# A change to a kernel

A Trainium2 kernel in raw Bass. Each change is traced through the code before it is run; then its result is given, and at the end why.

## The inputs

From the reference program:

~~~python
kernel_name = 'mk_seq_postln_d1_jaxref_r4_6ea376'
~~~

The reference program's inputs, by name, type and shape:

~~~text
L0_attn_x: float32 [1, 4096, 256]
L0_attn_Wqkv_w: float32 [256, 256]
L0_attn_Wqkv_b: float32 [256]
L0_attn_U: float32 [16, 32]
L0_attn_Wo_w: float32 [256, 256]
L0_ffn_w1_w: float32 [1024, 256]
L0_ffn_w1_s: float32 [1024]
L0_ffn_w2_w: float32 [1024, 256]
L0_ffn_w2_s: float32 [1024]
L0_ffn_h1_w: float32 [1024, 1024]
L0_ffn_h1_s: float32 [1024]
L0_ffn_h2_w: float32 [1024, 1024]
L0_ffn_h2_s: float32 [1024]
L0_ffn_w3_w: float32 [256, 1024]
L0_ffn_w3_s: float32 [256]
~~~

## The kernel

This version passes the check below. Parts that the changes do not touch are left out, as marked.

~~~python
from contextlib import ExitStack
import numpy as np
import concourse.bass as bass
from concourse import mybir
F32, F32R, BF16, I32 = mybir.dt.float32, mybir.dt.float32r, mybir.dt.bfloat16, mybir.dt.int32
ALU = mybir.AluOpType
ACT = mybir.ActivationFunctionType
AX = mybir.AxisListType
P = 128
N, D, H = 4096, 256, 16
DK = D // H
HALF = DK // 2
NT = N // P
QW = 512
NQ = N // QW
TQ = QW // P
HT = NT // H
KT = N // P
DC = D // P
# ... lines 20 to 22 left out
BL = 4
NBLK = H // BL
KQ = 8
KEYS = KQ * P
QPB = KT // KQ
PAIRS = 2 * KT
NB_ALL = NQ * NBLK
SLOTS = 3
RING = 6
ROUND = 1.5 * 2.0 ** 23
EPS = 1e-5
YS = 2
XB, FB = 3, 4
WCHUNKS = (2 * DC * HID + 2 * HC * HID + HC * D) // QW
SUM_LOW, SUM_HIGH = 1e-26, 1e37
# ... lines 38 to 61 stand in the diff
    def did(self, ins):
        ins.then_inc(self.sem, 1)
        self.n += 1
    def settle(self):
        self.eng.wait_ge(self.sem, self.base + self.n)
def postln_block(nc, a, out):
    ctx = ExitStack()
    with ctx:
        def sb(name, shape, dt):
            return ctx.enter_context(nc.sbuf_tensor(name, shape, dt))
        def sem(name):
            return ctx.enter_context(nc.semaphore(name))
        KSD = nc.dram_tensor("KSD", (H, 2 * DK + 1, N), F32).ap()
        QSD = nc.dram_tensor("QSD", (H, 2 * DK + 2, N), F32).ap()
# ... lines 76 to 83 left out
        qTb = sb("qTb", [P, TQ * DC, P], BF16)
        sm = sb("sm", [P, 8, H], F32)
# ... lines 86 to 89 left out
        same = sb("same", [P, QW], F32)
        flag = sb("flag", [1, 2], I32)
        epsc = sb("epsc", [P, 1], F32)
        def scope(*shapes):
            with ExitStack() as life:
                return [life.enter_context(nc.sbuf_tensor(*shape)) for shape in shapes]
        def weight_tiles(life, exact):
            dt, tag = (F32R, "r") if exact else (F32, "f")
            return [life.enter_context(nc.sbuf_tensor(name + tag, shape, dt)) for name, shape in (
                ("w12", [P, 2, DC, HID]), ("wh1", [P, HC, HID]), ("wh2", [P, HC, HID]), ("w3", [P, HC, D]))]
        def mlp_memory(exact, weights):
            dt, tag, parts = (F32R, "r", 2) if exact else (F32, "f", 1)
            xb, yb, qb2, SL, hf, a, b, x1 = scope(
# ... lines 103 to 105 left out
                ("SL" + tag, [P, 2, QW], F32),
                ("hf" + tag, [P, FB, QW], F32),
                ("hidden_a" + tag, [P, parts, HC, QW], dt),
                ("hidden_b" + tag, [P, parts, HC, QW], dt), ("x1T" + tag, [P, parts, DC, QW], dt))
# ... lines 110 to 112 left out
        with ExitStack() as life:
            weights = weight_tiles(life, True)
            PB, KSL, QSL, V17, accS, Y, LS, rl = scope(
                ("PB", [P, RING, 2 * QW], F32),
                ("KSL", [P, 2, 2, KEYS], F32R),
                ("QSL", [P, 2, 2, QW], F32R),
                ("V17", [P, NT, H, DK + 1], F32),
                ("accS", [P, QW], F32),
                ("Y", [P, YS, H, DK], F32),
                ("LS", [P, NB_ALL, H], F32),
                ("rl", [P, H], F32))
# ... lines 124 to 127 left out
        (TD, TP, xg, xq, qb, rq, rk, rkT, sqq, sqk, qhl, khl, sqr, kcr, rotq, rotk, bias, UTt, gblk, ones, nbk,
         kmp) = scope(
            ("TD", [P, 4 * QW], F32), ("TP", [P, 4 * QW], F32),
            ("xg", [P, 2, TQ, D], F32), ("xq", [P, TQ, D], F32), ("qb", [P, TQ, D], BF16),
            ("rq", [P, TQ, H, DK], F32), ("rk", [P, TQ, H, DK], F32), ("rkT", [P, 2, QW], F32),
            ("sqq", [P, 2, QW], F32R), ("sqk", [P, 2, QW], F32R),
            ("qhl", [P, 2, 2, QW], F32R), ("khl", [P, 2, 2, QW], F32R),
            ("sqr", [H, QW], F32R), ("kcr", [H, KEYS], F32R),
            ("rotq", [P, 2, NT, HALF], F32), ("rotk", [P, 2, HT * H * HALF], F32), ("bias", [P, D], F32),
            ("UTt", [2 * DK, P], F32), ("gblk", [P, P], F32), ("ones", [P, KEYS], F32),
            ("nbk", [P, 2, H], F32R), ("kmp", [H, 4 * H], F32))
        PS = ctx.enter_context(nc.psum_tensor("PS", [P, 8, QW], F32))
        ACC, MISC = PS[:, 6, :], PS[:, 7, :]
        MISCB = MISC.bitcast(BF16).rearrange("p (a b) -> p a b", b=P)
        W = TD[:, 0:1024].rearrange("p (w c d) -> p w c d", w=2, d=D)
        WA = TD[:, 1024:2048].rearrange("p (w c d) -> p w c d", w=2, d=D)
        WB = TP[:, 0:1024].rearrange("p (w c d) -> p w c d", w=2, d=D)
        WSG = TP[:, 1024:1536].bitcast(BF16).rearrange("p (w c d) -> p w c d", w=2, d=D)
        wc = [yq[:, :, :].rearrange("p i d -> p (i d)")[:, k * QW:(k + 1) * QW] for k in range(2)]
        wc16 = [qTb[:, 4 * k:4 * k + 4, :].rearrange("p a b -> p (a b)") for k in range(2)]
        consts_in, weights_in, x_in = sem("consts_in"), sem("weights_in"), [sem(f"x_in{k}") for k in range(2)]
# ... lines 149 to 155 stand in the diff
        q_out, k_out = [sem(f"q_out{g}") for g in range(NQ)], [sem(f"k_out{g}") for g in range(NQ)]
        qn_out, consts_out = [sem(f"qn_out{g}") for g in range(NQ)], [sem(f"consts_out{b}") for b in range(NBLK)]
        attended = sem("attended")
        y_back, x_back = sem("y_back"), sem("x_back")
        w_in = {e: [sem(f"w_in{k}_{e}") for k in range(4)] for e in (True, False)}
        w_count = {True: [16 * n for n in WPIECES], False: [16] * 4}
        wc_in, pool_step, weights_checked = [sem(f"wc_in{k}") for k in range(2)], sem("pool_step"), sem("weights_checked")
        stored = sem("stored")
        def attempt(tag, rows):
            at = {name: sem(f"{name}_{tag}") for name in (
                "scores_ready", "probs_ready", "probs_free", "acc_saved", "y_ready", "dve_step")}
            for name in ("k_in", "q_in", "y_out"):
                at[name] = [sem(f"{name}{k}_{tag}") for k in range(2)]
            at["rows"] = rows
            return at
        def wait_alone(eng, *waits):
            waits = [(sem, value if isinstance(value, int) else eng.to_reg(value)) for sem, value in waits]
            eng.wait_ge(consts_in, 16)
            for sem, value in waits:
                eng.wait_ge(sem, value)
        first, again = attempt("first", 3 * DK + 1), attempt("again", 3 * DK + 2)
        sums_checked, sums_T, flag_ready = sem("sums_checked"), sem("sums_T"), sem("flag_ready")
        m_in, m_done = sem("m_in"), sem("m_done")
        half_ready = [sem(f"half_ready{k}") for k in range(2)]
        half_used = [sem(f"half_used{k}") for k in range(2)]
        negmax_ready, negmaxT_ready, mrow_high, mrow_ready, mrow_out = (
            sem("negmax_ready"), sem("negmaxT_ready"), sem("mrow_high"), sem("mrow_ready"), sem("mrow_out"))
        final_ready = sem("final_ready")
        y_ready, yT_ready, yT_saved, o_ready = sem("y_ready"), sem("yT_ready"), sem("yT_saved"), sem("o_ready")
        var_ready, std_ready, x1_ready = sem("var_ready"), sem("std_ready"), sem("x1_ready")
        x1T_ready, x1T_saved = sem("x1T_ready"), sem("x1T_saved")
        l_ready = [sem(f"layer{k + 1}_ready") for k in range(4)]
        l_saved = [sem(f"layer{k + 1}_saved") for k in range(4)]
        l_read = [sem(f"layer{k + 1}_read") for k in range(3)]
        silu_saved, x1_split, dve_f = sem("silu_saved"), sem("x1_split"), sem("dve_f")
        oproj_bank = PS[:, 5:7, :].rearrange("p a (b d) -> p (a b) d", d=D)
        x1T_bank = PS[:, 5:7, :].rearrange("p a (b t) -> p (a b) t", t=P)
        out_bank = PS[:, 4:4 + TQ, 0:D]
        def maxima(v, s, m):
            s.did(v.tensor_scalar(m[:, 0, :], m[:, 0, :], 1e-6, None, ALU.max))
            s.settle()
            s.did(v.reciprocal(m[:, 1, :], m[:, 0, :]))
            s.did(v.tensor_scalar(m[:, 2, :], m[:, 0, :], 1.0 / 7.0, None, ALU.mult))
            s.settle()
        block = ctx.enter_context(nc.Block())
        K_DVE_F = {True: 50, False: 25}
        def keys_in(at, n0, q):
            b, k = divmod(q, QPB)
            if at is first:
                return b * 160 + (96 if k < 2 else 160)
            return n0 * (QPB * 32) + (q // 2 + 1) * 64
        def scores_pe(pe, at, n0, pair):
            unit, s = divmod(pair, 2)
            b, kt = divmod(unit, KT)
            q, k = divmod(b * KT + kt, KQ)
# ... lines 211 to 214 left out
            for e in range(2):
                r = slice(64 * e, 64 * e + at["rows"])
                ins = pe.matmul(PS[:, 2 * (pair % SLOTS) + e, :], KSL[r, q % 2, s, k * P:(k + 1) * P],
                                QSL[r, b % 2, s, :], start=True, stop=True, tile_position=(64 * e, 0))
            ins.then_inc(at["scores_ready"], 1)
        def sums_pe(pe, at, unit, hb):
            kt = unit % KT
            c, u = divmod(kt, HT)
            for i in range(BL):
                h = hb * BL + i
                ins = pe.matmul(ACC[i * VW:i * VW + DK + 1, :], V17[:, HT * h + u, c, :],
                                PB[:, (2 * unit + i // 2) % RING, (i % 2) * QW:(i % 2 + 1) * QW],
                                start=kt == 0, stop=kt == KT - 1, tile_position=(0, i * VW))
            ins.then_inc(at["probs_free"], 1)
        def attend_pe(pe, at, n0, blocks, one):
            units = blocks * KT
            for pair in range(SLOTS):
                scores_pe(pe, at, n0, pair)
            for unit in range(units):
                pe.wait_ge(at["probs_ready"], n0 * PAIRS + (2 * unit + 2 + one))
# ... lines 235 to 241 left out
        def attend_act(act, at, n0, blocks, one):
            for pair in range(2 * blocks * KT):
                act.wait_ge(at["scores_ready"], n0 * PAIRS + (pair + 1 + one))
                if pair >= RING or one:
                    act.wait_ge(at["probs_free"], n0 * KT + (max(0, (pair - RING) // 2 + 1) + one))
# ... lines 247 to 249 left out
        def attend_dve(v, at, n0, blocks, one):
            sums = accS[:, :].rearrange("p (b f) -> p b f", f=VW)
            for b in range(blocks):
                s = Steps(v, at["dve_step"], n0 * 2 + (2 * b + 2 * one))
                v.wait_ge(at["probs_free"], n0 * KT + (b * KT + KT + one))
# ... lines 255 to 259 left out
                s.did(v.tensor_copy(LS[:, bass.ds(n0 + b, 1), :].rearrange("p a i -> p (a i)"), sums[:, :, DK]))
                s.settle()
                if b >= YS or one:
                    v.wait_ge(at["y_out"][b % YS], n0 * 8 + (b // YS * 16 + one))
                v.tensor_tensor(Y[:, b % YS, :, :], sums[:, :, 0:DK], rl[:, :].unsqueeze(2).to_broadcast([P, H, DK]),
                                ALU.mult).then_inc(at["y_ready"], 1)
        y_rows = a["y"].rearrange("(n r) (q c) -> n (r q) c", n=NB_ALL, c=H * DK)
        def load_keys(sp, at, q):
            hb, k = divmod(q % (NBLK * QPB), QPB)
# ... lines 269 to 273 left out
        def load_consts(sp, at, q):
            hb = q // QPB % NBLK
# ... lines 276 to 279 left out
        def load_queries(sp, at, b, j):
            hb = b % NBLK
            qs = QSD.rearrange("(s e) r k -> e r s k", e=2)
            for e in range(2):
                for r0, r1, to in ((0, DK, 0), (0, at["rows"] - DK, DK)):
                    sp.dma_start(QSL[64 * e + to:64 * e + to + r1 - r0, b % 2, :, :].bitcast(F32),
                                 qs[e, r0:r1, 2 * hb:2 * hb + 2, bass.ds(j * QW, QW)]).then_inc(at["q_in"][b % 2], 16)
        def attend_sp(sp, at, n0, j0, blocks, one):
# ... lines 288 to 298 left out
            load_queries(sp, at, 0, j0)
            for q in range(blocks * QPB):
# ... lines 301 to 304 left out
                if q % QPB == 1:
                    if b > 0:
                        spill(b - 1)
                    if b + 1 < blocks:
                        load_queries(sp, at, b + 1, j0 + (b + 1) // NBLK)
            spill(blocks - 1)
        BANKS = (7, 0, 1, 2, 3, 4, 5)
        bank_number = {use: BANKS[use % len(BANKS)] if use < len(BEFORE) else 7 for use in USE.values()}
        bank_before = {use: max([k for k in range(use) if bank_number[k] == bank_number[use]], default=-1)
                       for use in USE.values()}
        def setup_pe(pe, what, i, g):
            use = USE[what, i, g]
            bank = PS[:, bank_number[use], :]
            if bank_before[use] >= 0:
                pe.wait_ge(setup_read, bank_before[use] + 1)
            if what == XT:
                pe.wait_ge(q_ready, g + 1)
                turned = bank.bitcast(BF16).rearrange("p (a b) -> p a b", b=P)
                for k in range(TQ):
                    for c in range(DC):
                        ins = pe.transpose(turned[:, k * DC + c, :], qb[:, k, c * P:(c + 1) * P], identb[:, :])
            elif what == PR:
                pe.wait_ge(qT_saved, g + 1)
                for k in range(2):
                    for c in range(DC):
                        ins = pe.matmul(bank[:, k * D:(k + 1) * D], qTb[:, (2 * i + k) * DC + c, :], sgn[:, 0, c, :],
                                        start=c == 0, stop=c == DC - 1)
            elif what in (KT_, QT_):
                src, ready = (rk, rk_ready) if what == KT_ else (rq, rq_ready)
                pe.wait_ge(ready, 2 * g + 2)
                for k in range(TQ):
# ... lines 336 to 342 stand in the diff
                pe.wait_ge(ready, g + 1)
                for half in range(2):
                    ins = pe.matmul(bank[0:H, :], nbk[:, half, :], src[:, half, :], start=half == 0, stop=half == 1)
            elif what == KM:
                pe.wait_ge(setup_read, USE[KN, 0, g] + 1)
# ... lines 348 to 353 stand in the diff
                    act.wait_ge(setup_full, USE[KN, 0, g - 1] + 1)
                act.activation(sqk[:, :, :], khl[:, 0, :, :].bitcast(F32), ACT.Abs).then_inc(k_abs, 1)
            if what == QT_ and i == 1:
                act.wait_ge(q_high, 2 * g + 2)
                if g:
                    act.wait_ge(setup_full, USE[QN, 0, g - 1] + 1)
                act.activation(sqq[:, :, :], qhl[:, 0, :, :].bitcast(F32), ACT.Abs).then_inc(q_abs, 1)
        def quantise(v, s, g):
            m = mx[:, g % 2, :, :]
            src = xg[:, g % 2, :, :]
            v.wait_ge(x_in[g % 2], 16 * (g // 2) + 16)
            s.did(v.tensor_reduce(m[:, 0, :], src, AX.X, ALU.max, apply_absolute_value=True))
            s.settle()
            maxima(v, s, m)
            for i in range(TQ):
                ins = v.tensor_scalar(xq[:, i, :], src[:, i, :], m[:, 1, i:i + 1], 7.0, ALU.mult, ALU.mult)
            ins.then_inc(x_used, 1)
            v.wait_ge(x_used, g + 1)
            if g:
                v.wait_ge(setup_full, USE[XT, 0, g - 1] + 1)
            v.tensor_scalar(qb[:, :, :], xq[:, :, :], ROUND, -ROUND, ALU.add, ALU.add).then_inc(q_ready, 1)
            v.wait_ge(q_ready, g + 1)
        def rotate_queries(v, s, g):
            t = [TD[:, k * QW:(k + 1) * QW].rearrange("p (i h f) -> p i h f", i=TQ, f=HALF) for k in range(4)]
            src = V17[:, g * TQ:(g + 1) * TQ, :, 0:DK]
            cos, sin = (rotq[:, k, g * TQ:(g + 1) * TQ, :].unsqueeze(2).to_broadcast([P, TQ, H, HALF]) for k in range(2))
            even, odd = src[:, :, :, 0:DK:2], src[:, :, :, 1:DK:2]
            if g:
                v.wait_ge(rq_ready, 2 * g)
            for k, (x, y) in enumerate(((even, cos), (odd, sin), (even, sin), (odd, cos))):
                s.did(v.tensor_tensor(t[k], x, y, ALU.mult))
            s.settle()
            if g:
# ... lines 387 to 405 stand in the diff
                ins.then_inc(setup_read, 1)
                if i == 1:
                    v.wait_ge(setup_read, use + 1)
                    v.tensor_tensor(V17[:, g * TQ:(g + 1) * TQ, :, 0:DK], xq[:, :, :].rearrange("p i (c f) -> p i c f", f=DK),
# ... lines 410 to 443 stand in the diff
                load_x(sp, g + 1)
            if what == KG and i == 1:
                sp.wait_ge(setup_read, USE[KG, 1, g] + 1)
                for p in range(2):
                    for half in range(2):
                        for u in range(2):
                            sp.dma_start(KSD[2 * g + u, (1 - p) * DK:(2 - p) * DK, half * (N // 2):(half + 1) * (N // 2)].rearrange(
                                "f (c k) -> c f k", c=8), khl[:, p, half, u * 256:(u + 1) * 256].bitcast(F32)).then_inc(k_out[g], 16)
            if what == QT_ and i == 1:
                sp.wait_ge(setup_read, USE[QT_, 1, g] + 1)
                for p in range(2):
                    for half in range(2):
                        sp.dma_start(QSD[8 * half:8 * half + 8, p * DK:(p + 1) * DK, g * QW:(g + 1) * QW],
                                     qhl[:, p, half, :].bitcast(F32)).then_inc(q_out[g], 16)
            if what == QN:
                sp.wait_ge(setup_read, USE[QN, 0, g] + 1)
                sp.dma_start(QSD[:, 2 * DK:2 * DK + 1, g * QW:(g + 1) * QW].rearrange("h a k -> (h a) k"),
                             sqr[:, :].bitcast(F32)).then_inc(qn_out[g], 16)
            if what == KM:
# ... lines 463 to 469 left out
        def first_pe(pe, at):
            units = NB_ALL * KT
            pe.wait_ge(setup_read, len(BEFORE))
            for pair in range(SLOTS):
                scores_pe(pe, at, 0, pair)
            for unit in range(units):
                pe.wait_ge(at["probs_ready"], 2 * unit + 2)
                for pair in (2 * unit + 3, 2 * unit + 4):
                    if pair < 2 * units:
                        scores_pe(pe, at, 0, pair)
                if unit in SETUP_AT:
                    setup_pe(pe, *SETUP_AT[unit])
                if unit % KT == 0:
                    pe.wait_ge(at["acc_saved"], unit // KT + 1)
                sums_pe(pe, at, unit, unit // KT % NBLK)
        def first_act(act, at):
            for pair in range(2 * NB_ALL * KT):
# ... lines 487 to 490 left out
                act.activation(PB[:, pair % RING, :], PS[:, slot:slot + 2, :].rearrange("p a b -> p (a b)"),
                               ACT.Exp).then_inc(at["probs_ready"], 1)
                if pair % 2 and (pair - 5) // 2 in SETUP_AT:
                    setup_act(act, *SETUP_AT[(pair - 5) // 2])
        def first_dve(v, s, at):
            for unit in range(SETUP_UNITS):
                if unit in SETUP_AT:
                    setup_dve(v, s, *SETUP_AT[unit])
                if unit % KT == KT - 1:
                    block_dve(v, at, unit // KT)
            for b in range(SETUP_UNITS // KT, NB_ALL):
                block_dve(v, at, b)
        def block_dve(v, at, b):
            sums = accS[:, :].rearrange("p (b f) -> p b f", f=VW)
            s = Steps(v, at["dve_step"], 2 * b)
            v.wait_ge(at["probs_free"], b * KT + KT)
# ... lines 507 to 510 left out
            s.did(v.reciprocal(rl[:, :], sums[:, :, DK]))
            s.did(v.tensor_copy(LS[:, b, :], sums[:, :, DK]))
            s.settle()
            if b >= YS:
                v.wait_ge(at["y_out"][b % YS], b // YS * 16)
            v.tensor_tensor(Y[:, b % YS, :, :], sums[:, :, 0:DK], rl[:, :].unsqueeze(2).to_broadcast([P, H, DK]),
                            ALU.mult).then_inc(at["y_ready"], 1)
        def first_sp(sp, at):
            for unit in range(NB_ALL * KT):
                if unit - 1 in SETUP_AT:
                    store_setup(sp, *SETUP_AT[unit - 1])
                if unit % KQ == KQ - 2:
                    q = unit // KQ + 2
                    if q < NB_ALL * QPB and q not in [QPB * b for b in KEYS_AT]:
                        sp.wait_ge(at["scores_ready"], (q - 1) * 2 * KQ)
                        load_keys(sp, at, q)
                        if q >= NBLK * QPB and q % QPB < 2:
                            load_consts(sp, at, q)
                for b in KEYS_AT:
                    if unit == KEYS_AT[b]:
                        sp.wait_ge(at["scores_ready"], (QPB * b - 1) * 2 * KQ)
                        for g in (2 * b, 2 * b + 1):
                            sp.wait_ge(k_out[g], 128)
                        load_keys(sp, at, QPB * b)
                    if unit == CONSTS_AT[b]:
                        sp.wait_ge(consts_out[b], 16)
                        load_consts(sp, at, QPB * b)
# ... lines 538 to 548 stand in the diff
            spill_first(sp, at, NB_ALL - 1)
        def spill_first(sp, at, b):
            sp.wait_ge(at["y_ready"], b + 1)
            sp.dma_start(y_rows[b], Y[:, b % YS, :, :].rearrange("p h f -> p (h f)")).then_inc(at["y_out"][b % YS], 16)
        rowmax = accS[:, 0:2 * NT].rearrange("p (t k) -> p t k", k=2)
        negmax = accS[:, 2 * NT:3 * NT]
        halves = [PS[:, 4 * k:4 * k + 4, :].rearrange("p a b -> p (a b)") for k in range(2)]
        def maxima_sp(sp):
            with sp.Fori(0, H) as h:
                wait_alone(sp, (m_done, h + 1))
                ks = KSD[bass.ds(h, 1)].rearrange("a r k -> (a r) k")
                qs = QSD[bass.ds(h, 1)].rearrange("a r k -> (a r) k")
                sp.dma_start(MK[0:2 * DK, :].bitcast(F32), ks[0:2 * DK, :]).then_inc(m_in, 16)
# ... lines 562 to 569 left out
        def maxima_pe(pe):
            pe.nop().then_inc(m_done, 1)
            for k in range(2):
                pe.nop().then_inc(half_used[k], 1)
            with pe.Fori(0, H) as h:
                pe.wait_ge(m_in, h * 64 + 64)
                pe.wait_ge(mrow_ready, h + 1)
                for t in range(NT):
                    for k in range(2):
                        pe.wait_ge(half_used[k], h * NT + (t + 1))
                        for i in range(4):
                            ins = pe.matmul(halves[k][:, i * QW:(i + 1) * QW], MQ[0:3 * DK, t * P:(t + 1) * P],
                                            MK[0:3 * DK, (4 * k + i) * QW:(4 * k + i + 1) * QW], start=True, stop=True)
                        ins.then_inc(half_ready[k], 1)
                pe.wait_ge(negmax_ready, h + 1)
                pe.transpose(PS[0:NT, 0, 0:P], negmax, ident[:, :]).then_inc(negmaxT_ready, 1)
                pe.nop().then_inc(m_done, 1)
        def maxima_dve(v):
            v.nop().then_inc(mrow_ready, 1)
            v.nop().then_inc(mrow_out, 1)
            with v.Fori(0, H) as h:
# ... lines 591 to 599 left out
                v.tensor_copy(mrow[0:NT, 0, :], PS[0:NT, 0, 0:P]).then_inc(mrow_high, 1)
                v.wait_ge(mrow_high, h + 1)
                v.tensor_tensor(mrow[0:NT, 1, :], PS[0:NT, 0, 0:P], mrow[0:NT, 0, :].bitcast(F32),
                                ALU.subtract).then_inc(mrow_ready, 1)
# ... lines 604 to 614 left out
        def weight_piece(exact, n):
# ... lines 616 to 618 left out
            for k in range(4):
                if n < WPIECES[k]:
                    return tiles[k][:, n * QW:(n + 1) * QW], w_in[exact][k]
# ... lines 622 to 635 left out
        def feed_sp(sp, exact):
# ... lines 637 to 667 left out
            sp.wait_ge(stored, 64 * NQ)
        def feed_pe(pe, exact):
# ... lines 670 to 703 left out
            def layer23(g, l, between):
                for o in range(HC):
                    if o >= 4:
                        pe.wait_ge(read[l], g * HC + o - 3)
                    bank = o + 5 if l == 2 else 7 + o // 2
                    for c in range(HC):
                        if o < 4 and c == 0:
                            pe.wait_ge(read[l - 1], g * HC + bank)
# ... lines 712 to 753 left out
        def feed_act(act, exact):
# ... lines 755 to 760 left out
            def part_o(g):
                act.wait_ge(yT_ready, g + 1)
                act.copy(qTb[:, :, :], MISCB[:, 0:8, :]).then_inc(yT_saved, 1)
# ... lines 764 to 795 left out
        def feed_dve(v, exact):
            xb, yb, qb2, SL, hf, _, _, _, hidden, x1p = mlp[exact]
            def split(sf, whole, parts, ready):
                sf.did(v.tensor_copy(parts[0], whole))
                sf.settle()
                v.tensor_tensor(parts[1], whole, parts[0], ALU.subtract).then_inc(ready, 1)
# ... lines 802 to 808 left out
            def part_y(sf, g):
# ... lines 810 to 818 left out
                v.tensor_scalar(qb2[:, :, :], yq[:, :, :], ROUND, -ROUND, ALU.add, ALU.add).then_inc(y_ready, 1)
            def norms(sf, call, x1_of, out_of):
                at = lambda g: xb[:, bass.ds(g % XB * TQ, TQ), :]
                todo = []
                if x1_of is not None:
                    v.wait_ge(o_ready, x1_of + 1)
                    for i in range(TQ):
                        sf.did(v.scalar_tensor_tensor(yq[:, i, :], oproj_bank[:, i, :], ma[:, 2, i:i + 1],
                                                      alpha[:, 1, :], ALU.mult, ALU.mult))
                    sf.settle()
                    v.wait_ge(x_back, x1_of * 64 + 64)
                    sf.did(v.tensor_tensor(yq[:, :, :], yq[:, :, :], at(x1_of), ALU.add))
# ... lines 831 to 833 left out
                wait_alone(v, (sf.sem, sf.base + sf.n))
                for k, src, _ in todo:
                    for i in range(TQ):
                        sf.did(v.bn_stats(st[:, k, i, :], src[:, i, :]))
                wait_alone(v, (sf.sem, sf.base + sf.n))
# ... lines 839 to 843 left out
                for k, _, _ in todo:
                    sf.did(v.reciprocal(rs[:, 1, k, :], rs[:, 0, k, :]))
                sf.settle()
                for k, src, ready in todo:
                    for i in range(TQ):
                        ins = v.tensor_scalar(src[:, i, :], src[:, i, :], mv[:, k, i, 0:1], rs[:, 1, k, i:i + 1],
                                              ALU.subtract, ALU.mult)
                    ins.then_inc(ready, 1)
                if x1_of is not None:
                    wait_alone(v, (x1_ready, x1_of + 1))
                    sf.did(v.tensor_copy(at(x1_of), yq[:, :, :]))
            def gate(sf, g):
                for o in range(HC):
                    v.wait_ge(silu_saved, g * HC + o + 1)
                    v.scalar_tensor_tensor(hf[:, o % FB, :] if exact else hidden[0][:, 0, o, :], PS[:, 2 * (o % 2) + 1, :], s12[:, 1, o:o + 1],
                                           SL[:, o % 2, :], ALU.mult, ALU.mult).then_inc((l_read if exact else l_saved)[0], 1)
# ... lines 860 to 862 left out
            def residual(sf, g):
                xg = xb[:, bass.ds(g % XB * TQ, TQ), :]
                v.wait_ge(l_ready[3], g + 1)
                v.tensor_tensor(yq[:, :, :], out_bank, s3[:, :].unsqueeze(1).to_broadcast([P, TQ, D]),
                                ALU.mult).then_inc(l_saved[3], 1)
                v.wait_ge(l_saved[3], g + 1)
                sf.did(v.tensor_tensor(xg, yq[:, :, :], xg, ALU.add))
            def body(g, more, first, base):
# ... lines 871 to 877 left out
                norms(sf, g + 2, g + 1 if more else None, None if first else g - 1)
# ... lines 879 to 884 left out
                sf.settle()
                residual(sf, g)
                return sf.n
            sf = Steps(v, dve_f)
            part_y(sf, 0)
            norms(sf, 1, 0, None)
            if exact:
                split_x1(sf, 0)
            n = sf.n
            n += body(0, True, True, n)
            K = K_DVE_F[exact]
            with v.Fori(1, NQ - 1) as g:
                k = body(g, True, False, (g - 1) * K + n)
                assert k == K, k
# ... lines 899 to 906 stand in the diff
                             (rotq[:, :, :, :], a["rotq"]), (rotk[:, :, :], a["rotk"]), (bias[:, :], a["bias"]),
                             (s3[:, :], a["s3"]), (s12[:, :, :], a["s12"])):
                sp.dma_start(dst, src).then_inc(consts_in, 16)
            for k, w in enumerate(("Wqkv", "Wo")):
                sp.dma_start(W[:, k, :, :], a[w].rearrange("(c p) d -> p c d", p=P)).then_inc(weights_in, 16)
            load_x(sp, 0)
            load_x(sp, 1)
            for v in BEFORE:
                store_setup(sp, *v)
                if v == (KM, 0, 1):
                    for g in range(2):
# ... lines 918 to 930 stand in the diff
                    sp.wait_ge(first["y_out"][k], 16 * (NB_ALL // 2))
                maxima_sp(sp)
                sp.wait_ge(again["dve_step"], 2)
                with sp.Fori(0, NQ) as j:
                    attend_sp(sp, again, j * NBLK, j, NBLK, 1)
                for k in range(2):
                    sp.wait_ge(again["y_out"][k], 16 * (NB_ALL // 2) + 1)
            for k in range(2):
                sp.wait_ge(first["y_out"][k], 16 * (NB_ALL // 2))
            sp.wait_ge(attended, 1)
# ... lines 941 to 965 stand in the diff
            pool.wait_ge(k_out[NQ - 1], 128)
            pool.wait_ge(qn_out[NQ - 1], 16)
            pool.wait_ge(consts_out[NBLK - 1], 16)
            for n in range(2):
                pool.dma_start(wc[n], a["mlp"][:, n * QW:(n + 1) * QW]).then_inc(wc_in[n], 16)
            for n in range(WCHUNKS):
                piece, ready = weight_piece(True, n)
                pool.dma_start(piece, a["mlp"][:, n * QW:(n + 1) * QW]).then_inc(ready, 16)
                k, step = n % 2, 4 * n + 1
                pool.wait_ge(wc_in[k], 16 * (n // 2 + 1))
                pool.wait_ge(pool_step, step)
                pool.tensor_copy(wc16[k], wc[k]).then_inc(pool_step, 1)
                pool.wait_ge(pool_step, step + 1)
                pool.tensor_tensor(wc[k], wc[k], wc16[k], ALU.subtract).then_inc(pool_step, 1)
# ... lines 980 to 982 left out
                pool.tensor_tensor(same[:, :], same[:, :], wc[k], ALU.mult).then_inc(pool_step, 1)
                pool.wait_ge(pool_step, step + 4)
                if n + 2 < WCHUNKS:
                    pool.dma_start(wc[k], a["mlp"][:, (n + 2) * QW:(n + 3) * QW]).then_inc(wc_in[k], 16)
            pool.nop().then_inc(weights_checked, 1)
# ... lines 988 to 990 left out
        def _(pe):
            pe.wait_ge(consts_in, 16 * 8)
            pe.wait_ge(dve_set, 3)
            ins = pe.matmul(PS[:, 0, 0:2 * DC], ones[:, 0:P], sm[:, 0, 0:2 * DC], start=True, stop=True)
            ins.then_inc(pe_set, 1)
            pe.wait_ge(dve_set, 7)
            for k in range(2):
                for c in range(DC):
                    ins = pe.matmul(PS[:, 1 + k, c * P:(c + 1) * P], ones[:, 0:P], accS[:, (k * DC + c) * P:(k * DC + c + 1) * P],
                                    start=True, stop=True)
            ins.then_inc(pe_set, 1)
            pe.matmul(PS[:, 3, 0:P], UTt[:, :], UTt[:, :], start=True, stop=True).then_inc(pe_set, 1)
# ... lines 1003 to 1009 left out
            for v in BEFORE:
                setup_pe(pe, *v)
            first_pe(pe, first)
# ... lines 1013 to 1016 left out
            with pe.If(sums_left_range(pe)):
                maxima_pe(pe)
                pe.nop().then_inc(again["scores_ready"], 1)
                pe.nop().then_inc(again["probs_free"], 1)
                with pe.Fori(0, NQ) as j:
                    attend_pe(pe, again, j * NBLK, NBLK, 1)
            feed(pe, feed_pe)
        @block.scalar
        def _(act):
            for v in BEFORE:
                setup_act(act, *v)
            first_act(act, first)
            with act.If(sums_left_range(act)):
                act.nop().then_inc(again["probs_ready"], 1)
                with act.Fori(0, NQ) as j:
                    attend_act(act, again, j * NBLK, NBLK, 1)
            feed(act, feed_act)
        @block.vector
        def _(v):
# ... lines 1036 to 1049 left out
            for k in range(4):
                v.tensor_scalar(accS[:, k * P:(k + 1) * P], ident[:, :], sm[:, 1, k:k + 1], None, ALU.mult).then_inc(dve_set, 1)
# ... lines 1052 to 1061 left out
            v.tensor_tensor(WSG, WA, WB, ALU.subtract).then_inc(dve_set, 1)
# ... lines 1063 to 1066 left out
            v.tensor_copy(alpha[:, 0, :], PS[:, 1, 0:D]).then_inc(dve_set, 1)
            v.tensor_copy(alpha[:, 1, :], PS[:, 2, 0:D]).then_inc(dve_set, 1)
            v.tensor_tensor(gblk[:, :], PS[:, 3, 0:P], gblk[:, :], ALU.mult).then_inc(dve_set, 1)
# ... lines 1070 to 1077 left out
            v.nop().then_inc(first["acc_saved"], 1)
# ... lines 1079 to 1082 left out
            v.wait_ge(first["y_ready"], NB_ALL)
# ... lines 1084 to 1093 left out
            v.tensor_scalar(flag[:, :], sm[0:1, 6, 0:2], -1.0, 1.0, ALU.mult, ALU.add).then_inc(flag_ready, 1)
            with v.If(sums_left_range(v)):
# ... lines 1096 to 1100 left out
                v.nop().then_inc(again["y_ready"], 1)
                for k in range(YS):
                    v.nop().then_inc(again["y_out"][k], 1)
                with v.Fori(0, NQ) as j:
                    attend_dve(v, again, j * NBLK, NBLK, 1)
            v.nop().then_inc(attended, 1)
            feed(v, feed_dve)
def kernel(**inputs):
# ... lines 1109 to 1118 left out
    rk = rot_tables(H * (p[:, None, None] + P * np.arange(HT)[None, :, None]) + np.arange(H)[None, None, :])
# ... lines 1120 to 1148 left out
~~~

## The check

Each version is built for the chip and then run in the instruction-level simulator with its race detector on. The run must end, and the outputs must be finite and agree with the reference within bounds. A version can fail by a data race, a semaphore race, a deadlock, NaN or inf, wrong values, a read of memory that it has not written, or a refusal by the build. The simulator fills memory that was never written with NaN and refuses most reads of bytes that still belong to an earlier tile. The race detector takes semaphore waits and drains, with what follows from them, as order. Queue order serves between TensorE's matmuls and transposes, except in the row-tile case below; on another engine it does not order a compute instruction's write after an earlier compute instruction's read, whatever the distance. It also counts as data races, when nothing orders them, two engines on one PSUM bank and 32-partition quadrant, reads included; two matmuls from different row tiles of one tiling mode into one bank and quadrant; and two Pool instructions in which different Q7 cores both read or both write the same 16 partitions, the cores being counted from each operand's start partition. A wait on an engine's compute instruction covers its earlier compute instructions. Most reads of SBUF or PSUM bytes last written under another tensor's name are refused, padding included.

## Change 1, to the kernel above

~~~diff
--- before.py
+++ after.py
@@ -38,24 +38,32 @@
 SHIFT = 0.04
 WPIECES = [2 * DC * HID // QW, HC * HID // QW, HC * HID // QW, HC * D // QW]
 XT, PR, KT_, KG, KN, KM, QT_, QN = "XT", "PR", "KT", "KG", "KN", "KM", "QT", "QN"
-BEFORE = [(XT, 0, 0)]
-for _g in range(2):
-    BEFORE += [(PR, 0, _g), (PR, 1, _g), (XT, 0, _g + 1), (KT_, 0, _g), (KT_, 1, _g), (KG, 0, _g), (KG, 1, _g),
-               (KN, 0, _g)] + [(KM, 0, _g)] * (_g % 2) + [(QT_, 0, _g), (QT_, 1, _g), (QN, 0, _g)]
-BEFORE += [(PR, 0, 2), (PR, 1, 2), (XT, 0, 3)]
+BEFORE = [(XT, 0, 0), (PR, 0, 0), (PR, 1, 0), (KT_, 0, 0), (KT_, 1, 0), (XT, 0, 1), (KG, 0, 0), (KG, 1, 0),
+          (QT_, 0, 0), (QT_, 1, 0), (PR, 0, 1), (PR, 1, 1), (KN, 0, 0), (QN, 0, 0), (KT_, 0, 1), (KT_, 1, 1),
+          (KG, 0, 1), (KG, 1, 1), (KN, 0, 1), (KM, 0, 1), (XT, 0, 2), (PR, 0, 2), (PR, 1, 2)]
 SETUP_AT = {}
-for _g, _u in zip(range(2, NQ), range(-2, 100, 15)):
-    _at = [(_u, PR, 0, _g), (_u + 1, PR, 1, _g), (_u + 4, XT, 0, _g + 1), (_u + 8, KT_, 0, _g), (_u + 9, KT_, 1, _g),
-           (_u + 10, KG, 0, _g), (_u + 11, KG, 1, _g), (_u + 13, KN, 0, _g), (_u + 14, KM, 0, _g), (_u + 17, QT_, 0, _g),
-           (_u + 18, QT_, 1, _g), (_u + 21, QN, 0, _g)]
-    for _t, *_v in _at:
-        if tuple(_v) not in BEFORE and (_v[0] != XT or _v[2] < NQ) and (_v[0] != KM or _g % 2):
-            assert _t not in SETUP_AT
-            SETUP_AT[_t] = tuple(_v)
+for _g, _xt, _pr, _kt, _kg, _kn, _km in ((2, 0, 0, 1, 3, 7, 0), (3, 9, 10, 16, 18, 22, 24), (4, 23, 25, 34, 36, 40, 0),
+                                         (5, 41, 42, 48, 50, 54, 56), (6, 55, 57, 66, 68, 72, 0),
+                                         (7, 73, 74, 80, 82, 86, 88)):
+    for _u, *_v in ((_xt, XT, 0, _g), (_pr, PR, 0, _g), (_pr + 1, PR, 1, _g), (_kt, KT_, 0, _g), (_kt + 1, KT_, 1, _g),
+                    (_kg, KG, 0, _g), (_kg + 1, KG, 1, _g), (_kn, KN, 0, _g), (_km, KM, 0, _g)):
+        if tuple(_v) not in BEFORE and (_v[0] != KM or _g % 2):
+            assert _u not in SETUP_AT
+            SETUP_AT[_u] = tuple(_v)
+for _g in range(1, NQ):
+    _u = 88 + 10 * _g
+    SETUP_AT.update({_u: (QT_, 0, _g), _u + 1: (QT_, 1, _g), _u + 5: (QN, 0, _g)})
+AFTER = {(PR, 1, 0): [("keys", 0), ("quantise", 1), ("queries", 0)], (QN, 0, 0): [("quantise", 2)], (KM, 0, NQ - 1): [("queries", 1)]}
+for _g in range(1, NQ):
+    AFTER[PR, 1, _g] = [("keys", _g)]
+    if 2 <= _g < NQ - 1:
+        AFTER[KG, 1, _g] = [("quantise", _g + 1)]
+    if _g < NQ - 1:
+        AFTER[QN, 0, _g] = [("queries", _g + 1)]
 USE = {_v: _k for _k, _v in enumerate(BEFORE + [SETUP_AT[_u] for _u in sorted(SETUP_AT)])}
 assert len(USE) == len(BEFORE) + len(SETUP_AT)
 SETUP_UNITS = max(SETUP_AT) + 4
-KEYS_AT, CONSTS_AT = {1: 26, 2: 57, 3: 86}, {1: 29, 2: 60, 3: 89}
+KEYS_AT, CONSTS_AT = {1: 24, 2: 56, 3: 88}, {1: 27, 2: 59, 3: 91}
 class Steps:
     def __init__(self, eng, sem, base=0):
         self.eng, self.sem, self.base, self.n = eng, sem, base, 0
@@ -149,7 +157,7 @@
         dve_set, pe_set = sem("dve_set"), sem("pe_set")
         dve_p, dve_c = sem("dve_p"), sem("dve_c")
         x_used, q_ready, proj_saved, qT_saved = sem("x_used"), sem("q_ready"), sem("proj_saved"), sem("qT_saved")
-        rq_ready, rk_ready, pool_rot = sem("rq_ready"), sem("rk_ready"), sem("pool_rot")
+        rq_ready, rk_ready, rk_saved = sem("rq_ready"), sem("rk_ready"), sem("rk_saved")
         setup_full, setup_read = sem("setup_full"), sem("setup_read")
         q_high, k_high, q_abs, k_abs = sem("q_high"), sem("k_high"), sem("q_abs"), sem("k_abs")
         consts_ready, dve_s = sem("consts_ready"), sem("dve_s")
@@ -336,7 +344,7 @@
                     ins = pe.transpose(bank[:, k * P:(k + 1) * P], src[:, k, 8 * i:8 * i + 8, :].rearrange("p a f -> p (a f)"),
                                        ident[:, :])
             elif what == KG:
-                pe.wait_ge(setup_read, USE[KT_, i, g] + 1)
+                pe.wait_ge(rk_saved, 2 * g + i + 1)
                 ins = pe.matmul(bank, gblk[:, :], rkT[:, i, :], start=True, stop=True)
             elif what in (KN, QN):
                 src, ready = (sqk, k_abs) if what == KN else (sqq, q_abs)
@@ -348,6 +356,23 @@
                 ins = pe.transpose(bank[0:H, 0:H], kmp[:, 0:H], ident[0:H, 0:H])
             ins.then_inc(setup_full, 1)
         def setup_act(act, what, i, g):
+            use = USE[what, i, g]
+            bank = PS[:, bank_number[use], :]
+            if use < len(BEFORE) and what in (XT, KT_, KG, QT_):
+                act.wait_ge(setup_full, use + 1)
+                if what == XT:
+                    if g:
+                        act.wait_ge(setup_full, USE[PR, 1, g - 1] + 1)
+                    act.copy(qTb[:, :, :].rearrange("p a b -> p (a b)"), bank.bitcast(BF16)).then_inc(qT_saved, 1)
+                elif what == KT_:
+                    if g:
+                        act.wait_ge(setup_full, USE[KG, i, g - 1] + 1)
+                    act.copy(rkT[:, i, :], bank).then_inc(rk_saved, 1)
+                else:
+                    hl, high, out, count = (khl, k_high, k_out, 128) if what == KG else (qhl, q_high, q_out, 64)
+                    if i == 0 and g:
+                        act.wait_ge(out[g - 1], count)
+                    act.copy(hl[:, 0, i, :], bank).then_inc(high, 1)
             if what == KG and i == 1:
                 act.wait_ge(k_high, 2 * g + 2)
                 if g:
@@ -387,19 +412,42 @@
                 v.wait_ge(setup_full, USE[QT_, 1, g - 1] + 1)
             v.tensor_tensor(rq[:, :, :, 0:HALF], t[0], t[1], ALU.subtract).then_inc(rq_ready, 1)
             v.tensor_tensor(rq[:, :, :, HALF:DK], t[2], t[3], ALU.add).then_inc(rq_ready, 1)
+        def keys_of(x):
+            return x.rearrange("p i c f -> p (i c) f").rearrange("p (h k) f -> p h k f", h=TQ // HT)
+        def rotate_keys(v, s, g):
+            t = [TP[:, k * QW:(k + 1) * QW].rearrange("p (h k f) -> p h k f", h=TQ // HT, f=HALF) for k in range(4)]
+            cos, sin = (rotk[:, k, :].rearrange("p (k f) -> p k f", f=HALF).unsqueeze(1).to_broadcast(
+                [P, TQ // HT, HT * H, HALF]) for k in range(2))
+            rkv = keys_of(rk[:, :, :, :])
+            src = keys_of(V17[:, g * TQ:(g + 1) * TQ, :, 0:DK])
+            even, odd = src[:, :, :, 0:DK:2], src[:, :, :, 1:DK:2]
+            if g:
+                v.wait_ge(rk_ready, 2 * g)
+            for k, (x, y) in enumerate(((even, cos), (odd, sin), (even, sin), (odd, cos))):
+                s.did(v.tensor_tensor(t[k], x, y, ALU.mult))
+            s.settle()
+            if g:
+                v.wait_ge(setup_full, USE[KT_, 1, g - 1] + 1)
+            v.tensor_tensor(rkv[:, :, :, 0:HALF], t[0], t[1], ALU.subtract).then_inc(rk_ready, 1)
+            v.tensor_tensor(rkv[:, :, :, HALF:DK], t[2], t[3], ALU.add).then_inc(rk_ready, 1)
         def setup_dve(v, s, what, i, g):
             use = USE[what, i, g]
             bank = PS[:, bank_number[use], :]
-            v.wait_ge(setup_full, use + 1)
+            before = use < len(BEFORE)
             if what == XT:
-                if g:
-                    v.wait_ge(setup_full, USE[PR, 1, g - 1] + 1)
-                s.did(v.tensor_copy(qTb[:, :, :].rearrange("p a b -> p (a b)"), bank.bitcast(BF16)))
-                s.settle()
-                v.nop().then_inc(qT_saved, 1)
-                v.nop().then_inc(setup_read, 1)
+                if before:
+                    v.wait_ge(qT_saved, g + 1)
+                    v.nop().then_inc(setup_read, 1)
+                else:
+                    v.wait_ge(setup_full, use + 1)
+                    if g:
+                        v.wait_ge(setup_full, USE[PR, 1, g - 1] + 1)
+                    v.tensor_copy(qTb[:, :, :].rearrange("p a b -> p (a b)"), bank.bitcast(BF16)).then_inc(qT_saved, 1)
+                    v.wait_ge(qT_saved, g + 1)
+                    v.nop().then_inc(setup_read, 1)
             elif what == PR:
                 m = mx[:, g % 2, :, :]
+                v.wait_ge(setup_full, use + 1)
                 for k in range(2):
                     ins = v.scalar_tensor_tensor(xq[:, 2 * i + k, :], bank[:, k * D:(k + 1) * D],
                                                  m[:, 2, 2 * i + k:2 * i + k + 1], alpha[:, 0, :], ALU.mult, ALU.mult)
@@ -410,34 +458,48 @@
                                     bias[:, :].rearrange("p (c f) -> p c f", f=DK).unsqueeze(1).to_broadcast([P, TQ, H, DK]),
                                     ALU.add).then_inc(proj_saved, 1)
                     v.wait_ge(proj_saved, g + 1)
-                    if g + 1 < NQ:
-                        quantise(v, s, g + 1)
             elif what == KT_:
-                v.tensor_copy(rkT[:, i, :], bank).then_inc(setup_read, 1)
+                if before:
+                    v.wait_ge(rk_saved, 2 * g + i + 1)
+                    v.nop().then_inc(setup_read, 1)
+                else:
+                    v.wait_ge(setup_full, use + 1)
+                    v.tensor_copy(rkT[:, i, :], bank).then_inc(rk_saved, 1)
+                    v.wait_ge(rk_saved, 2 * g + i + 1)
+                    v.nop().then_inc(setup_read, 1)
             elif what in (KG, QT_):
                 hl, high, out, count = (khl, k_high, k_out, 128) if what == KG else (qhl, q_high, q_out, 64)
+                v.wait_ge(setup_full, use + 1)
                 if i == 0 and g:
                     v.wait_ge(out[g - 1], count)
                     v.wait_ge(k_abs if what == KG else q_abs, g)
-                v.tensor_copy(hl[:, 0, i, :], bank).then_inc(high, 1)
+                if not before:
+                    v.tensor_copy(hl[:, 0, i, :], bank).then_inc(high, 1)
                 v.wait_ge(high, 2 * g + i + 1)
                 v.tensor_tensor(hl[:, 1, i, :], bank, hl[:, 0, i, :].bitcast(F32), ALU.subtract).then_inc(setup_read, 1)
             elif what == QN:
+                v.wait_ge(setup_full, use + 1)
                 if g:
                     v.wait_ge(qn_out[g - 1], 16)
                 v.tensor_copy(sqr[:, :], bank[0:H, :]).then_inc(setup_read, 1)
             elif what == KN:
+                v.wait_ge(setup_full, use + 1)
                 v.tensor_reduce(kmp[:, 2 * g:2 * g + 2], bank[0:H, :].rearrange("p (u k) -> p u k", u=2), AX.X,
                                 ALU.max).then_inc(setup_read, 1)
-                if g % 2 == 0:
-                    rotate_queries(v, s, g)
             elif what == KM:
+                v.wait_ge(setup_full, use + 1)
                 v.tensor_reduce(kmp[:, H:H + 1], bank[0:H, 0:H], AX.X, ALU.max).then_inc(setup_read, 1)
                 v.wait_ge(setup_read, use + 1)
                 if g > 1:
                     v.wait_ge(consts_out[g // 2 - 1], 16)
                 v.tensor_scalar(kcr[:, :], ones[0:H, :], kmp[:, H:H + 1], -SHIFT, ALU.mult, ALU.mult).then_inc(consts_ready, 1)
-                rotate_queries(v, s, g)
+            for task, n in AFTER.get((what, i, g), []):
+                if task == "quantise":
+                    quantise(v, s, n)
+                elif task == "keys":
+                    rotate_keys(v, s, n)
+                else:
+                    rotate_queries(v, s, n)
         def store_setup(sp, what, i, g):
             if what == XT and g + 1 < NQ and g:
                 sp.wait_ge(x_used, g)
@@ -538,11 +600,10 @@
                     if unit == CONSTS_AT[b] + 6:
                         load_consts(sp, at, QPB * b + 1)
                 b = unit // KT
-                if unit % KT == 5 and b + 1 < NB_ALL:
-                    if b + 1 == NBLK:
-                        for g in range(1, NQ):
-                            sp.wait_ge(q_out[g], 64)
-                            sp.wait_ge(qn_out[g], 16)
+                if unit % KT == 17 and b + 1 < NB_ALL:
+                    if (b + 1) % NBLK == 0:
+                        sp.wait_ge(q_out[(b + 1) // NBLK], 64)
+                        sp.wait_ge(qn_out[(b + 1) // NBLK], 16)
                     load_queries(sp, at, b + 1, (b + 1) // NBLK)
                 if unit % KT == 3 and b > 0:
                     spill_first(sp, at, b - 1)
@@ -899,8 +960,6 @@
             n += (NQ - 2) * K
             n += body(NQ - 1, False, False, n)
             norms(Steps(v, dve_f, n), NQ + 2, None, NQ - 1)
-        def keys_of(x):
-            return x.rearrange("p i c f -> p (i c) f").rearrange("p (h k) f -> p h k f", h=TQ // HT)
         @block.sync
         def _(sp):
             for dst, src in ((ident[:, :], a["ident"]), (gblk[:, :], a["mask"]), (UTt[:, :], a["UT"]),
@@ -918,13 +977,12 @@
                         sp.wait_ge(k_out[g], 128)
                     for q in range(2):
                         load_keys(sp, first, q)
+                    sp.wait_ge(q_out[0], 64)
+                    sp.wait_ge(qn_out[0], 16)
+                    load_queries(sp, first, 0, 0)
                     sp.wait_ge(consts_out[0], 16)
                     for q in range(2):
                         load_consts(sp, first, q)
-                if v == (QN, 0, 0):
-                    sp.wait_ge(q_out[0], 64)
-                    sp.wait_ge(qn_out[0], 16)
-                    load_queries(sp, first, 0, 0)
             first_sp(sp, first)
             with sp.If(sums_left_range(sp)):
                 for k in range(2):
@@ -941,25 +999,6 @@
             feed(sp, feed_sp)
         @block.gpsimd
         def _(pool):
-            t = [TP[:, k * QW:(k + 1) * QW].rearrange("p (h k f) -> p h k f", h=TQ // HT, f=HALF) for k in range(4)]
-            cos, sin = (rotk[:, k, :].rearrange("p (k f) -> p k f", f=HALF).unsqueeze(1).to_broadcast(
-                [P, TQ // HT, HT * H, HALF]) for k in range(2))
-            rkv = keys_of(rk[:, :, :, :])
-            for g in range(NQ):
-                src = keys_of(V17[:, g * TQ:(g + 1) * TQ, :, 0:DK])
-                even, odd = src[:, :, :, 0:DK:2], src[:, :, :, 1:DK:2]
-                pool.wait_ge(proj_saved, g + 1)
-                if g:
-                    pool.wait_ge(rk_ready, 2 * g)
-                pool.tensor_tensor(t[0], even, cos, ALU.mult).then_inc(pool_rot, 1)
-                pool.tensor_tensor(t[1], odd, sin, ALU.mult).then_inc(pool_rot, 1)
-                pool.tensor_tensor(t[2], even, sin, ALU.mult).then_inc(pool_rot, 1)
-                pool.tensor_tensor(t[3], odd, cos, ALU.mult).then_inc(pool_rot, 1)
-                pool.wait_ge(pool_rot, g * 4 + 4)
-                if g:
-                    pool.wait_ge(setup_full, USE[KT_, 1, g - 1] + 1)
-                pool.tensor_tensor(rkv[:, :, :, 0:HALF], t[0], t[1], ALU.subtract).then_inc(rk_ready, 1)
-                pool.tensor_tensor(rkv[:, :, :, HALF:DK], t[2], t[3], ALU.add).then_inc(rk_ready, 1)
             pool.memset(same[:, :], 1.0).then_inc(pool_step, 1)
             pool.wait_ge(setup_read, len(USE))
             pool.wait_ge(q_out[NQ - 1], 64)
~~~

### Trace

1. The hunks in order.
- Constants: new `BEFORE` (23 uses), new `SETUP_AT` units, new table `AFTER`, `KEYS_AT` 24/56/88, `CONSTS_AT` 27/59/91.
- Semaphores: `pool_rot` goes and `rk_saved` comes.
- `setup_pe` KG waits on `rk_saved` instead of `setup_read`.
- `setup_act`: for uses in `BEFORE`, ScalarE copies a bank to `qTb`, `rkT`, `khl` high or `qhl` high.
- `rotate_keys` on VectorE writes `TP` and `rk`. `setup_dve` splits on `before` and runs the `AFTER` tasks.
- `first_sp`: queries load at `unit % KT == 17`, with waits on one `q_out`/`qn_out`.
- `keys_of` moves up. The sync block moves the first `load_queries`. The Pool rotation is removed.

2. Table completeness. Units by g: g=2 has KT 1,2, KG 3,4, KN 7. g=3 has XT 9, PR 10,11, KT 16,17, KG 18,19, KN 22, KM 24. g=4 has 23; 25,26; 34,35; 36,37; 40. g=5 has 41; 42,43; 48,49; 50,51; 54; 56. g=6 has 55; 57,58; 66,67; 68,69; 72. g=7 has 73; 74,75; 80,81; 82,83; 86; 88. Queries sit at 98,99,103 up to 158,159,163. No unit repeats, so the asserts hold. The total is 92: 8+16+16+16+8+4+16+8.

3. Tasks. Keys g follow PR 1 g, for all g. Quantise: 1 after PR 1 0, 2 after QN 0, and 3..7 after KG 1 2..6. Queries: 0 after PR 1 0, 1 after KM 7, 2..7 after QN 1..6. Every consumer follows its producer: XT 3 at 9 after KG at 4, XT 7 at 73 after KG at 69, QT 1 at 98 after KM at 88.

4. Do `xq`, `mx` and `qb` survive? Quantise(2) rewrites `xq` and `mx[:, 0]`. PR 1 1 (index 11) precedes QN 0 (index 13), and `v.wait_ge(proj_saved, g + 1)` covers VectorE's earlier reads. `qb` is guarded by `setup_full` for XT g-1. Quantise(2) needs the third x load, issued at store XT 1 after `x_used` 1, which quantise(1) gives. Closed.

5. Nop increments. The Trainium skill's PSUM page warns that a nop's increment can fire before earlier engine instructions finish. Could `v.nop().then_inc(setup_read, 1)` overtake an outstanding `setup_read` increment? In `BEFORE`, KT index 3 follows PR 1 0, whose wait on `setup_read` is `use + 1`. KT 4 and XT 5 follow nops only. KT index 14 follows QN, but quantise(2) settles in between, and a wait on a later VectorE instruction covers the QN copy. XT index 20 follows KM, which waits on `setup_read`. Outside `BEFORE`, each nop comes after a wait on the copy's own `qT_saved` or `rk_saved`, which covers the preceding KN reduce too. No early count exists.

6. ScalarE copy to `qTb`: it waits for XT's `setup_full` and for PR 1 g-1's, so the PE reads are finished. PE's PR waits `qT_saved` g+1. Increments 1..3 are ScalarE's; the fourth is VectorE's at unit 9, after VectorE has waited for 3. No wait can be met by a wrong increment. `rk_saved` likewise has 4 from ScalarE, then VectorE's fifth at unit 1.

7. ScalarE overwrites `khl[:, 0, 0, :]` at KG 0 1 while its own Abs of g=0 read it. Queue order does not order that pair, and ScalarE's explicit wait on `out[g - 1]` does not cover the Abs. Is the Abs covered? KN 0 0 (index 12) on PE waits on `k_abs` 1, and ScalarE then waits `setup_full` 17 before copying, which PE reaches only after KN 0 0. Covered. VectorE's read of the high half preceded its `setup_read` increment, on which the k_out stores wait. `qhl` gets ScalarE copies only for g=0.

8. PSUM. For KG and QT, VectorE waits `high` before reading the bank ScalarE read, so the two readers do not meet. For XT and KT, `setup_read` rises only after ScalarE's copy. Bank reuse and `pe.wait_ge(setup_read, len(BEFORE))` therefore cover ScalarE. ScalarE may read PSUM, and its destinations are SBUF, bf16, float32 or F32R.

9. Early banks: PR 1 0 goes to bank 1, which held the `alpha` source. `qT_saved` now comes from ScalarE, so, as far as the printed lines show, the order of that alpha read rests on quantise(0) standing after it. The call of quantise(0), and waits near it, are left out (lines 1063 to 1082 and 1003 to 1009). Nothing printed shows it earlier; this is residual risk.

10. `rotate_keys`: `t` is four [P, 2, 32, 8] views, 512 columns each of `TP`. Sources have three free dimensions, legal on VectorE in SBUF. `V17` is waited through `proj_saved`. `t` reuse waits `rk_ready` 2g, and `rk` reuse waits KT 1 g-1. Trips: g=1, PR index 11 against KT index 4; g=4, unit 26 against 17; g=7, unit 75 against 67. No cycle. `rotate_queries(0)` now overwrites `TD` earlier; waits after PR cover VectorE's earlier reads of it. Some early readers of `TD` lie in left-out lines.

11. ScalarE's Abs for unit u comes after exp of pair 2u+5, whose scores PE issues at unit u+1. PE may therefore need `k_abs` only beyond KG1+1: KN 7 against 4, 22 against 19, 40 against 37, 54 against 51, 72 against 69, 86 against 83. QN is at u+5 against u+1. No deadlock. At unit 159, VectorE runs QT 1 7 before `block_dve(4)`, so PE's acc_saved wait at 160 is served, and `q_abs` follows before 163.

12. Key loads. b=1: SP waits scores 48 at unit 24; KG 3 is stored at SP unit 20; consts at 27 follow KM 3's store at 25; second consts at 33 follow `load_keys` 5 at 30 and precede `load_keys` 6 at 38. b=2: KG 5 stored at 52 before 56, KM 5 at 57 before 59. b=3: KG 7 stored at 84 before 88, KM 7 at 89 before 91, second consts at 97 after keys 13 at 94. Slot sequences give 96 then 160 per block, as `keys_in` expects.

13. Query loads at unit 32b+17 overwrite slot (b+1)%2, last read in block b-1. The SP wait at 32b+14 is for `scores_ready` (4b+2)*16, beyond 64b. For b+1=4, unit 113 waits `q_out[1]`, stored by SP at 100, and `qn_out[1]` at 104. Later groups: g=2 stored by 114, needed at 241; g=7 by 164, needed at 881. All seven are waited before the second attempt. The first load waits q_out[0] and qn_out[0]; those stores stand before KM in `BEFORE`.

14. Pool: with rotation gone, does its weight DMA overwrite live setup tiles? It waits `setup_read` 92, which is QN 7, with no AFTER task behind it. That covers all VectorE rotations, and PE and ScalarE through `setup_full` and `q_abs`. Earlier `q_out`, `k_out`, `qn_out` are chained by VectorE's waits. `same` is its own tile, so the earlier memset is harmless.

15. No fault was found. The riskiest new access is ScalarE's rewrite of `khl` high at KG 0 1, closed by PE's `k_abs` wait before `setup_full` 17. Remaining doubt lies in left-out set-up lines of step 9. The forecast is a pass.

Verdict before the run: it passes the check (chance of passing: 84 in 100).

### Result

The version passed the check. It also gave the right result on a Trainium2 chip.

## Why change 1 passed

A near version deadlocked:

~~~text
DeadlockException: Deadlock detected!
simulate(): machine quiescent with 40 timeline(s) still parked — deadlock:
  core 0 I-17110: parked on SemWait { wait: SyncWait { sync_type: semaphore, id: 167, ant_name: Some("scores_ready_first"), wait_mode: sem_ge_imm, wait_value: Some(225), wait_reg: None }, receive_overhead_ns: 4 }
  core 0 I-1759: parked on SemWait { wait: SyncWait { sync_type: semaphore, id: 116, ant_name: Some("setup_read"), wait_mode: sem_ge_imm, wait_value: Some(92), wait_reg: None }, receive_overhead_ns: 8 }
[cut]
~~~

From that version to this one:

~~~diff
--- before.py
+++ after.py
@@ -601,5 +601,5 @@
                         load_consts(sp, at, QPB * b + 1)
                 b = unit // KT
-                if unit % KT == 5 and b + 1 < NB_ALL:
+                if unit % KT == 17 and b + 1 < NB_ALL:
                     if (b + 1) % NBLK == 0:
                         sp.wait_ge(q_out[(b + 1) // NBLK], 64)
~~~

The place that could most easily break is the sync engine's own order. In `first_sp` the stores and the waits on them stand in one program. `SETUP_AT` puts `(QN, 0, 1)` at unit 103, and `if unit - 1 in SETUP_AT:` stores it at sync unit 104. The query load for b+1 = 4 waits on `qn_out[(b + 1) // NBLK]`, that is `qn_out[1]`. With `unit % KT == 17` the wait stands at unit 113, after the store.

With `== 5` it stood at unit 101. `q_out[1]` was already stored at unit 100, but the store that raises `qn_out[1]` lay behind the wait, so sync blocked itself. It then never reached unit 102, where `load_keys` fetches q = 14, the keys of units 112 to 119. PE lacks them for pair 224, so `scores_ready_first` stops at 224. The parked wait for 225 is exactly that pair, likely ScalarE's. PE stops at unit 110, before later set-up uses such as QN 2 at 113, so `setup_read` never reaches 92, the value that Pool waits for.

The deciding rule comes from the code: an engine cannot pass a wait whose only increment its own later instruction starts.

The trace in hindsight. The forecast was right. Step 13 decided it: it set the wait at unit 113 against the stores at 100 and 104, though step 15 ranked the `khl` rewrite as riskier.

Step 4 is false in "after `x_used` 1, which quantise(1) gives": `quantise(g)` waits for `x_used` g + 1, so value 1 comes from quantise(0) and quantise(1) brings it to 2. The load goes to `xg` slot 0, which quantise(0) read, so the conclusion stands.

Step 9 rested on left-out lines, as did step 10 for early readers of `TD`. The passing check found no race there in the simulator, and the chip gave the right result.

To carry over. When set-up steps are rescheduled in a kernel where one engine both issues stores and waits on their semaphores, compare the unit of each wait with the unit at which that same engine issues the store, for the first group that needs it.
